# A change to a kernel

A Trainium2 kernel in raw Bass. Each change is traced through the code before it is run; then its result is given, and at the end why.

## The inputs

From the reference program:

~~~python
kernel_name = 'mk_metaformer_d1_conv_nchw256_r4_a75ec5'
_drawn_inputs = setup_inputs
def setup_inputs(seed: int=0):
    np.random.seed(seed)
    _w = jnp.asarray
    def _rec_inputs():
        import jax
        import jax.numpy as jnp
        _gk = jax.random.key(seed)
        x = 7.22e-05 + 1 * jax.random.normal(jax.random.fold_in(_gk, 1), (8, 64, 16, 16), jnp.float32)
        return x
    x = _rec_inputs()
    def _L0_conv_setup():
        import jax, jax.numpy as jnp
        import numpy as np
        key = jax.random.key(seed)
        ks = jax.random.split(key, 7)
        B, C, H, W = (8, 64, 16, 16)
        Ck, Cv, Co = (32, 32, 64)
        s = lambda fan_in: 1.0 / np.sqrt(fan_in)
        return {'x': jax.random.normal(ks[0], (B, C, H, W), dtype=jnp.float32), 'w_kq': jax.random.normal(ks[1], (Ck, C), dtype=jnp.float32) * s(C), 'b_kq': jax.random.normal(ks[2], (Ck,), dtype=jnp.float32) * s(C), 'w_v': jax.random.normal(ks[3], (Cv, C), dtype=jnp.float32) * s(C), 'b_v': jax.random.normal(ks[4], (Cv,), dtype=jnp.float32) * s(C), 'w_o': jax.random.normal(ks[5], (Co, Cv), dtype=jnp.float32) * s(Cv), 'b_o': jax.random.normal(ks[6], (Co,), dtype=jnp.float32) * s(Cv)}
    _L0_conv_all = _L0_conv_setup()
    _L0_conv_in = {k: v for k, v in _L0_conv_all.items() if k in ('w_kq', 'b_kq', 'w_v', 'b_v', 'w_o', 'b_o')}
    del _L0_conv_all
    def _L0_ffn_setup():
        import jax, jax.numpy as jnp
        import numpy as np
        N_EXPERTS = 8
        TOP_K = 2
        key = jax.random.key(seed)
        ks = jax.random.split(key, 5)
        B, T, C, E, H = (8, 512, 64, 8, 682)
        scale = 1.0 / np.sqrt(C)
        return {'x': jax.random.normal(ks[0], (B, T, C), dtype=jnp.float32), 'router_w': jax.random.normal(ks[1], (E, C), dtype=jnp.float32) * scale, 'w1': jax.random.normal(ks[2], (E, H, C), dtype=jnp.float32) * scale, 'w2': jax.random.normal(ks[3], (E, C, H), dtype=jnp.float32) * (1.0 / np.sqrt(H)), 'w3': jax.random.normal(ks[4], (E, H, C), dtype=jnp.float32) * scale}
    _L0_ffn_all = _L0_ffn_setup()
    _L0_ffn_in = {k: v for k, v in _L0_ffn_all.items() if k in ('router_w', 'w1', 'w2', 'w3')}
    del _L0_ffn_all
    return {'x': x, 'L0_conv_w_kq': _L0_conv_in['w_kq'], 'L0_conv_b_kq': _L0_conv_in['b_kq'], 'L0_conv_w_v': _L0_conv_in['w_v'], 'L0_conv_b_v': _L0_conv_in['b_v'], 'L0_conv_w_o': _L0_conv_in['w_o'], 'L0_conv_b_o': _L0_conv_in['b_o'], 'L0_ffn_router_w': _L0_ffn_in['router_w'], 'L0_ffn_w1': _L0_ffn_in['w1'], 'L0_ffn_w2': _L0_ffn_in['w2'], 'L0_ffn_w3': _L0_ffn_in['w3']}
def setup_inputs(seed=0):
    import zlib
    import numpy as np
    out = dict(_drawn_inputs(seed))
    spreads = {}
    factors = {'L0_conv_b_kq': 4.796}
    for name, (base, spread) in spreads.items():
        noise = np.random.default_rng([zlib.crc32(name.encode()), seed]).standard_normal(out[name].shape)
        drawn = base * np.exp(spread * noise) if base else spread * noise
        out[name] = jnp.asarray(drawn.astype(out[name].dtype))
    for name, factor in factors.items():
        out[name] = (out[name] * factor).astype(out[name].dtype)
    return out
~~~

## The kernel

This version passes the check below.

~~~python
from contextlib import ExitStack
import concourse.bass as bass
from concourse import mybir
F32 = mybir.dt.float32
F32R = mybir.dt.float32r
ALU = mybir.AluOpType
ACT = mybir.ActivationFunctionType
AX = mybir.AxisListType
B, C, N = 8, 64, 256
CK = 32
E, H = 8, 682
P = 128
TILES = B * N // P
BLK = 512
NBLK = B * N // BLK
TPB = BLK // P
BPB = BLK // N
PAIRS = E // 2
CHUNKS = -(-2 * H // P)
SEAM = H // P
SLOTS = SEAM + 1
PW = CHUNKS * P
STEPS = PAIRS * CHUNKS
LAG = 4
RING = 4
EPS = (1e-6, 1e-5)
ROT = 16
DVE_LO = (6, 11, 16, 22, 27, 33, 38)
def metaformer(nc, x_tok, projections, value_output, b_o, w1_t, w3_t, w2_t, out):
    with ExitStack() as ctx:
        def sb(name, shape, dt=F32):
            return ctx.enter_context(nc.sbuf_tensor(name, shape, dt))
        def sem(name):
            return ctx.enter_context(nc.semaphore(name))
        bank = [ctx.enter_context(nc.psum_tensor(f"bank{i}", [P, BLK], F32)) for i in range(8)]
        ident = sb("ident", [P, P])
        order_val = sb("order_val", [P, E])
        neg_half = sb("neg_half", [P, TILES])
        ones_row = sb("ones_row", [1, P])
        pick_gate = sb("pick_gate", [2 * E, E, P], F32R)
        fold = sb("fold", [P, C])
        w1_raw = sb("w1_raw", [P, 2, PW])
        w3_raw = sb("w3_raw", [P, 2, PW])
        w2_raw = sb("w2_raw", [P, 2, 2 * SLOTS, C])
        w1_split = sb("w1_split", [P, PAIRS, PW], F32R)
        w3_split = sb("w3_split", [P, PAIRS, PW], F32R)
        w2_split = sb("w2_split", [P, PAIRS * 2 * SLOTS, 2, C], F32R)
        proj = sb("proj", [P, CK + E + 1])
        wk = sb("wk", [P, P // CK, CK], F32R)
        vo = sb("vo", [CK, 3 * C + 1])
        bo = sb("bo", [1, C])
        wu = sb("wu", [P, C], F32R)
        router = sb("router", [P, E], F32R)
        x_sb = sb("x_sb", [P, TILES, C])
        x_bias = sb("x_bias", [P, TILES, C])
        t_sb = sb("t_sb", [P, TILES, C])
        tn = sb("tn", [P, 2, TPB, 2, C])
        parts = sb("parts", [P, 2, TILES, 6])
        moments = sb("moments", [P, 2, TILES, 2])
        variance = sb("variance", [P, 2, TILES])
        rstd = sb("rstd", [P, 2, TILES])
        t_hi = sb("t_hi", [P, NBLK * BLK], F32R)
        t_lo = sb("t_lo", [P, NBLK * BLK], F32R)
        tT = sb("tT", [C, NBLK * BLK])
        u_sb = sb("u_sb", [P, TILES, C + 1])
        neg_max = sb("neg_max", [P, B, 2])
        bias = sb("bias", [P, C])
        inv_sum = sb("inv_sum", [P, B, 2])
        logits = sb("logits", [P, TILES, E])
        probsT = sb("probsT", [P, 2, 2, N])
        small = sb("small", [P, 6, TILES])
        is_top = sb("is_top", [P, 2, TILES, E])
        rest = sb("rest", [P, TILES, E])
        expo = sb("expo", [P, TILES, E])
        picked = sb("picked", [P, TILES, E])
        t_stage = sb("t_stage", [P, TPB, 2, C])
        gates = sb("gates", [P, TILES, 2, E], F32R)
        gate_stage = sb("gate_stage", [P, TPB, 2 * E])
        gateT = sb("gateT", [2 * E, BLK], F32R)
        act_sb = sb("act_sb", [P, 2, BLK])
        hid = sb("hid", [P, RING, BLK])
        hid_hi = sb("hid_hi", [P, RING, BLK], F32R)
        hid_lo = sb("hid_lo", [P, RING, BLK], F32R)
        gate_b = sb("gate_b", [P, 2, BLK])
        gated = sb("gated", [P, BLK])
        acc = sb("acc", [P, BLK])
        x_hi = t_hi[:].rearrange("p (k n) -> p k n", n=BLK)
        x_lo = t_lo[:].rearrange("p (k n) -> p k n", n=BLK)
        probs = act_sb[:].rearrange("p r (i n) -> p r i n", n=N)
        kq_left, kq_right = hid_hi[:, 2:4, :], hid_lo[:, 2:4, :]
        xn = hid[:].rearrange("p r (t h c) -> p (r t) h c", h=2, c=C)
        wv, wo = vo[:, 0:2 * C], vo[:, 2 * C:3 * C]
        bk, bv = proj[:, CK + E:], vo[:, 3 * C:]
        x_loaded = [sem("x_loaded_first"), sem("x_loaded_rest")]
        consts_loaded = sem("consts_loaded")
        raw_loaded = [sem("raw_loaded0"), sem("raw_loaded1")]
        stored = sem("stored")
        consts_made = sem("consts_made")
        pool_step = sem("pool_step")
        dve_step = sem("dve_step")
        dve_consts = sem("dve_consts")
        moments_ready = sem("moments_ready")
        variance_ready = sem("variance_ready")
        rstd_ready = sem("rstd_ready")
        xn_ready = sem("xn_ready")
        xT_done, x_hi_ready, x_lo_ready = sem("xT_done"), sem("x_hi_ready"), sem("x_lo_ready")
        kq_done, kq_hi_ready, kq_lo_ready = sem("kq_done"), sem("kq_hi_ready"), sem("kq_lo_ready")
        kq_stacked = sem("kq_stacked")
        u_done, u_copied = sem("u_done"), sem("u_copied")
        wu_done, bias_done, bias_added = sem("wu_done"), sem("bias_done"), sem("bias_added")
        bias_copied = sem("bias_copied")
        sim_done = sem("sim_done")
        max_ready = sem("max_ready")
        probs_ready = sem("probs_ready")
        probsT_done = sem("probsT_done")
        probsT_copied = [sem("probsT_copied_dve"), sem("probsT_copied_act")]
        attn_done = sem("attn_done")
        sum_inverted = sem("sum_inverted")
        t_ready = sem("t_ready")
        tn_ready = sem("tn_ready")
        tnT_done = sem("tnT_done")
        hi_ready, lo_ready = sem("t_hi_ready"), sem("t_lo_ready")
        t_staged = sem("t_staged")
        tT_done, tT_copied = sem("tT_done"), sem("tT_copied")
        logits_done, logits_copied = sem("logits_done"), sem("logits_copied")
        shifted, exponents = sem("shifted"), sem("exponents")
        gates_ready = sem("gates_ready")
        w_hi_made, w_lo_made = sem("w_hi_made"), sem("w_lo_made")
        h1_done, h3_done = sem("h1_done"), sem("h3_done")
        silu_done = sem("silu_done")
        hid_done = sem("hid_done")
        hid_hi_made = sem("hid_hi_made")
        hid_lo_pool, hid_lo_dve = sem("hid_lo_pool"), sem("hid_lo_dve")
        hid_used = sem("hid_used")
        stage_copied = sem("stage_copied")
        gateT_done = sem("gateT_done")
        bank6_read = sem("bank6_read")
        spread_done, spread_copied = sem("spread_done"), sem("spread_copied")
        y_gated = sem("y_gated")
        acc_added = sem("acc_added")
        fold_done = sem("fold_done")
        S_BANK, PT_BANK, O_BANK, U_BANK = bank[0:2], bank[2:4], bank[4], bank[5]
        T_BANK, K_BANK = bank[6], bank[7]
        H1_BANK, H3_BANK, Y_BANK = bank[0:2], bank[2:4], bank[4:6]
        CONST_DMAS = 3
        RAW_DMAS = 5
        def tiles(k):
            return slice(TPB * k, TPB * (k + 1))
        def cols(k):
            return slice(BLK * k, BLK * (k + 1))
        def step_no(base, place):
            return base * STEPS + place
        def lo_wait(eng, base, place):
            blk, s = divmod(place, STEPS)
            n_dve = sum(d < s for d in DVE_LO)
            if s in DVE_LO:
                eng.wait_ge(hid_lo_dve, base * len(DVE_LO) + blk * len(DVE_LO) + n_dve + 1)
            else:
                n_pool = STEPS - len(DVE_LO)
                eng.wait_ge(hid_lo_pool, base * n_pool + blk * n_pool + s - n_dve + 1)
        FIRST = [CHUNKS * (e // 2) + SEAM * (e % 2) for e in range(E)]
        LAST = [f + SEAM for f in FIRST]
        ROUTE_AT = 4
        STAGE_AT = 8
        SPREAD_AT = {max(f + LAG, STAGE_AT + 3 + 2 * e + 2 * (e >= 2)): e for e, f in enumerate(FIRST)}
        SPREAD_COPY_AT = {at + 1: e for at, e in SPREAD_AT.items()}
        TRANSPOSE_T_AT = STAGE_AT + 7
        GATE_AT = {(l + LAG + 1 + (e == 1)) % STEPS: (e, (l + LAG + 1) // STEPS) for e, l in enumerate(LAST) if e}
        GATE_AT[STAGE_AT + 5] = (0, 0)
        FOLD_AT, RESULT_AT = STAGE_AT + 3, STAGE_AT + 4
        TAIL = RESULT_AT + 1
        def run_blocks(eng, tick):
            for place in range(ROT):
                tick(0, place, first=True, tail=False)
            with eng.Fori(0, NBLK - 1) as blk:
                for place in range(ROT, STEPS + ROT):
                    tick(blk, place, first=False, tail=False)
            for place in range(ROT, STEPS + TAIL):
                tick(NBLK - 1, place, first=False, tail=place >= STEPS)
        block = ctx.enter_context(nc.Block())
        @block.sync
        def _(sp):
            own = (tiles(0), slice(TPB, TILES))
            sp.dma_start(x_sb[:, own[0], :], x_tok[:, own[0], :]).then_inc(x_loaded[0], 16)
            sp.dma_start(proj[:], projections).then_inc(consts_loaded, 16)
            sp.dma_start(vo[:], value_output).then_inc(consts_loaded, 16)
            sp.dma_start(bo[:], b_o).then_inc(consts_loaded, 16)
            sp.dma_start(x_sb[:, own[1], :], x_tok[:, own[1], :]).then_inc(x_loaded[1], 16)
            for q in range(PAIRS):
                r = q % 2
                if q >= 2:
                    sp.wait_ge(w_lo_made, 3 * (q - 1))
                for raw, src in ((w1_raw, w1_t), (w3_raw, w3_t)):
                    for half in range(2):
                        sp.dma_start(raw[C * half:C * half + C, r, :], src[:, q, :]).then_inc(raw_loaded[r], 16)
                sp.dma_start(w2_raw[:, r, :, :], w2_t[:, q, :, :]).then_inc(raw_loaded[r], 16)
            with sp.Fori(0, NBLK - 1) as blk:
                sp.wait_ge(bank6_read, blk * 2 + 3)
                sp.dma_start(out[:, bass.ds(blk * BPB, BPB), :],
                             tT[:, bass.ds(blk * BLK, BLK)].rearrange("c (b n) -> c b n", n=N)).then_inc(stored, 16)
            sp.wait_ge(bank6_read, 2 * NBLK)
            sp.dma_start(out[:, BPB * (NBLK - 1):, :],
                         tT[:, cols(NBLK - 1)].rearrange("c (b n) -> c b n", n=N)).then_inc(stored, 16)
            sp.wait_ge(stored, 16 * NBLK)
        @block.gpsimd
        def _(pool):
            nc.gpsimd.memset(ident[:], 0.0).then_inc(pool_step, 1)
            nc.gpsimd.memset(neg_half[:], -0.5).then_inc(consts_made, 1)
            pool.wait_ge(pool_step, 1)
            nc.gpsimd.affine_select(out=ident[:], in_=ident[:], compare_op=ALU.not_equal, fill=1.0, base=0,
                                    pattern=[[-1, P]], channel_multiplier=1).then_inc(consts_made, 1)
            nc.gpsimd.iota(order_val[:], pattern=[[-1, E]], base=E, channel_multiplier=0, allow_small_or_imprecise_dtypes=True
                          ).then_inc(consts_made, 1)
            def inverse_deviation(norm, k):
                pool.wait_ge(moments_ready, NBLK * norm + k + 1)
                nc.gpsimd.tensor_scalar(variance[:, norm, tiles(k)], moments[:, norm, tiles(k), 1], EPS[norm], None,
                                        ALU.add).then_inc(variance_ready, 1)
                pool.wait_ge(variance_ready, NBLK * norm + k + 1)
                nc.gpsimd.tensor_tensor(rstd[:, norm, tiles(k)], variance[:, norm, tiles(k)], neg_half[:, tiles(k)],
                                        ALU.pow).then_inc(rstd_ready, 1)
            def split_low(q):
                r = q % 2
                pool.wait_ge(raw_loaded[r], 16 * RAW_DMAS * (q // 2 + 1))
                pool.wait_ge(rstd_ready, NBLK + q)
                pool.wait_ge(bias_added, 1)
                for i, (raw, split) in enumerate(((w1_raw, w1_split), (w3_raw, w3_split))):
                    pool.wait_ge(w_hi_made, 3 * q + i + 1)
                    lo = split[C:P, q, :]
                    nc.gpsimd.tensor_tensor(lo, raw[C:P, r, :], lo.bitcast(F32), ALU.subtract).then_inc(w_lo_made, 1)
                pool.wait_ge(w_hi_made, 3 * q + 3)
                pool.wait_ge(w_lo_made, 3 * q + 2)
                part = slice(2 * SLOTS * q, 2 * SLOTS * (q + 1))
                nc.gpsimd.tensor_tensor(w2_split[:, part, 1, :], w2_raw[:, r, :, :],
                                        w2_split[:, part, 0, :].bitcast(F32), ALU.subtract).then_inc(w_lo_made, 1)
            pool.wait_ge(consts_made, 3)
            for k in range(NBLK):
                inverse_deviation(0, k)
            pool.wait_ge(bias_copied, 1)
            nc.gpsimd.tensor_tensor(x_bias[:], x_sb[:], bias[:].unsqueeze(1).to_broadcast([P, TILES, C]),
                                    ALU.add).then_inc(bias_added, 1)
            split_low(0)
            for k in range(NBLK):
                inverse_deviation(1, k)
                if k + 1 < PAIRS:
                    split_low(k + 1)
            def tick(base, place, first, tail):
                s = place % STEPS
                if s in DVE_LO or tail:
                    return
                n = step_no(base, place)
                pool.wait_ge(hid_hi_made, n + 1)
                if not (first and place < RING):
                    pool.wait_ge(hid_used, n - RING + 1)
                nc.gpsimd.tensor_tensor(hid_lo[:, s % RING, :], hid[:, s % RING, :],
                                        hid_hi[:, s % RING, :].bitcast(F32), ALU.subtract).then_inc(hid_lo_pool, 1)
            run_blocks(pool, tick)
        @block.scalar
        def _(act):
            def x_high(k):
                act.wait_ge(xT_done, k + 1)
                nc.scalar.copy(x_hi[:, k, :], T_BANK[:]).then_inc(x_hi_ready, 1)
            def kq_high(k):
                act.wait_ge(kq_done, k + 1)
                if k >= 2:
                    act.wait_ge(sim_done, BPB * (k - 1))
                nc.scalar.activation(kq_left[:, k % 2, :], K_BANK[:], ACT.Identity, bias=bk).then_inc(kq_hi_ready, 1)
            def kq_stack(k):
                act.wait_ge(kq_lo_ready, k + 1)
                for part in range(P // CK):
                    rows, src = slice(CK * part, CK * (part + 1)), slice(2 * CK * (part % 2), 2 * CK * (part % 2) + CK)
                    nc.scalar.copy(kq_right[rows, k % 2, :], kq_left[src, k % 2, :]).then_inc(kq_stacked, 1)
            def u_copy(k):
                act.wait_ge(u_done, k + 1)
                nc.scalar.copy(u_sb[:, tiles(k), 0:C],
                               U_BANK[:, 0:TPB * C].rearrange("p (t c) -> p t c", c=C)).then_inc(u_copied, 1)
            def exponentials(b):
                act.wait_ge(max_ready, b + 1)
                if b >= 2:
                    act.wait_ge(probsT_done, b - 1)
                for i in range(2):
                    nc.scalar.activation(probs[:, b % 2, i, :], S_BANK[b % 2][:, N * i:N * (i + 1)], ACT.Exp,
                                         bias=neg_max[:, b, i:i + 1]).then_inc(probs_ready, 1)
            def probsT_copy(b):
                act.wait_ge(probsT_done, b + 1)
                if b >= 2:
                    act.wait_ge(attn_done, b - 1)
                nc.scalar.copy(probsT[:, b % 2, :, :], PT_BANK[b % 2][:]).then_inc(probsT_copied[1], 1)
            def t_high(k):
                act.wait_ge(tnT_done, k + 1)
                nc.scalar.copy(t_hi[:, cols(k)], T_BANK[:]).then_inc(hi_ready, 1)
            def split_high(q):
                r = q % 2
                act.wait_ge(raw_loaded[r], 16 * RAW_DMAS * (q // 2 + 1))
                nc.scalar.copy(w1_split[:, q, :], w1_raw[:, r, :]).then_inc(w_hi_made, 1)
                nc.scalar.copy(w3_split[:, q, :], w3_raw[:, r, :]).then_inc(w_hi_made, 1)
                nc.scalar.copy(w2_split[:, 2 * SLOTS * q:2 * SLOTS * (q + 1), 0, :],
                               w2_raw[:, r, :, :]).then_inc(w_hi_made, 1)
            x_high(0)
            act.wait_ge(consts_loaded, 16 * CONST_DMAS)
            kq_high(0)
            u_copy(0)
            kq_stack(0)
            x_high(1)
            exponentials(0)
            exponentials(1)
            kq_high(1)
            u_copy(1)
            kq_stack(1)
            split_high(0)
            for k in range(NBLK):
                probsT_copy(BPB * k + 1)
                if k + 1 < NBLK:
                    exponentials(BPB * (k + 1))
                    exponentials(BPB * (k + 1) + 1)
                if k + 2 < NBLK:
                    x_high(k + 2)
                if k >= 1:
                    t_high(k - 1)
                if k + 2 < NBLK:
                    kq_high(k + 2)
                    u_copy(k + 2)
                    kq_stack(k + 2)
                if k + 1 < PAIRS:
                    split_high(k + 1)
            def tick(base, place, first, tail):
                s = place % STEPS
                n = step_no(base, place)
                if not tail:
                    act.wait_ge(h1_done, n + 1)
                    if not (first and place < 2):
                        act.wait_ge(hid_done, n - 1)
                    nc.scalar.activation(act_sb[:, s % 2, :], H1_BANK[s % 2][:], ACT.Silu).then_inc(silu_done, 1)
                if place >= 1 and place <= STEPS or not tail and not (first and place == 0):
                    r = (s - 1) % RING
                    act.wait_ge(hid_done, n)
                    if not (first and place < RING + 1):
                        act.wait_ge(hid_used, n - RING)
                    nc.scalar.copy(hid_hi[:, r, :], hid[:, r, :]).then_inc(hid_hi_made, 1)
                if first and place == ROUTE_AT - 2:
                    t_high(NBLK - 1)
                if first and place == ROUTE_AT:
                    act.wait_ge(shifted, 1)
                    nc.scalar.activation(expo[:], picked[:], ACT.Exp).then_inc(exponents, 1)
                if s == TRANSPOSE_T_AT + 1 and not tail:
                    act.wait_ge(tT_done, base + place // STEPS + 1)
                    nc.scalar.copy(tT[:, bass.ds((base + place // STEPS) * BLK, BLK)],
                                   bank[7][0:C, :]).then_inc(tT_copied, 1)
                if s in SPREAD_COPY_AT and not tail:
                    e = SPREAD_COPY_AT[s]
                    ee = base * E + E * (place // STEPS) + e
                    act.wait_ge(spread_done, ee + 1)
                    if not (first and e < 2):
                        act.wait_ge(y_gated, ee - 1)
                    nc.scalar.copy(gate_b[:, e % 2, :], bank[7][:]).then_inc(spread_copied, 1)
            run_blocks(act, tick)
        @block.vector
        def _(dve):
            steps = [0]
            def chain(ins):
                steps[0] += 1
                ins.then_inc(dve_step, 1)
                dve.wait_ge(dve_step, steps[0])
            def statistics(norm, k, src):
                for t in range(TPB * k, TPB * (k + 1)):
                    ins = nc.vector.bn_stats(parts[:, norm, t, :], src[:, t, :])
                chain(ins)
                for t in range(TPB * k, TPB * (k + 1)):
                    ins = nc.vector.bn_aggr(moments[:, norm, t, :], parts[:, norm, t, :])
                ins.then_inc(moments_ready, 1)
            def normalise(norm, k, src, dst, done):
                dve.wait_ge(rstd_ready, NBLK * norm + k + 1)
                for t in range(TPB):
                    tile = TPB * k + t
                    ins = nc.vector.tensor_scalar(dst[:, t, :, :], src[:, tile:tile + 1, :].to_broadcast([P, 2, C]),
                                                  moments[:, norm, tile, 0:1], rstd[:, norm, tile:tile + 1],
                                                  ALU.subtract, ALU.mult)
                ins.then_inc(done, 1)
            def normalise_x(k):
                normalise(0, k, x_sb, xn[:, tiles(k), :, :], xn_ready)
            def t_statistics(k):
                dve.wait_ge(t_ready, TPB * (k + 1))
                statistics(1, k, t_sb)
            def normalise_t(k):
                if k >= 2:
                    dve.wait_ge(tnT_done, k - 1)
                normalise(1, k, t_sb, tn[:, k % 2, :, :, :], tn_ready)
            def x_low(k):
                dve.wait_ge(x_hi_ready, k + 1)
                nc.vector.tensor_tensor(x_lo[:, k, :], T_BANK[:], x_hi[:, k, :].bitcast(F32),
                                        ALU.subtract).then_inc(x_lo_ready, 1)
            def kq_low(k):
                dve.wait_ge(kq_hi_ready, k + 1)
                if k >= 2:
                    dve.wait_ge(sim_done, BPB * (k - 1))
                low = kq_left[2 * CK:P, k % 2, :]
                nc.vector.scalar_tensor_tensor(out=low, in0=K_BANK[2 * CK:P, :], scalar=bk[2 * CK:P],
                                               in1=low.bitcast(F32), op0=ALU.add,
                                               op1=ALU.subtract).then_inc(kq_lo_ready, 1)
            def row_max(b):
                dve.wait_ge(sim_done, b + 1)
                nc.vector.tensor_reduce(neg_max[:, b, :], S_BANK[b % 2][:].rearrange("p (i n) -> p i n", n=N),
                                        AX.X, ALU.max, negate=True).then_inc(max_ready, 1)
            def probsT_copy(b):
                dve.wait_ge(probsT_done, b + 1)
                if b >= 2:
                    dve.wait_ge(attn_done, b - 1)
                nc.vector.tensor_copy(probsT[:, b % 2, :, :], PT_BANK[b % 2][:].rearrange("p (j n) -> p j n", n=N)
                                      ).then_inc(probsT_copied[0], 1)
            def residual(b):
                at = (b % BPB) * 2 * (C + 1)
                o = O_BANK[:, at:at + 2 * (C + 1)].rearrange("p (i c) -> p i c", c=C + 1)
                dve.wait_ge(attn_done, BPB * (b // BPB + 1))
                if b == 0:
                    dve.wait_ge(bias_added, 1)
                nc.vector.reciprocal(inv_sum[:, b, :], o[:, :, C]).then_inc(sum_inverted, 1)
                dve.wait_ge(sum_inverted, b + 1)
                for i in range(2):
                    nc.vector.scalar_tensor_tensor(out=t_sb[:, 2 * b + i, :], in0=o[:, i, 0:C],
                                                   scalar=inv_sum[:, b, i:i + 1], in1=x_bias[:, 2 * b + i, :],
                                                   op0=ALU.mult, op1=ALU.add).then_inc(t_ready, 1)
            def t_low(k):
                dve.wait_ge(hi_ready, k + 1)
                nc.vector.tensor_tensor(t_lo[:, cols(k)], T_BANK[:], t_hi[:, cols(k)].bitcast(F32),
                                        ALU.subtract).then_inc(lo_ready, 1)
            def logits_copy(k):
                dve.wait_ge(logits_done, k + 1)
                nc.vector.tensor_copy(logits[:, tiles(k), :],
                                      K_BANK[:, 0:TPB * E].rearrange("p (t e) -> p t e", e=E)
                                      ).then_inc(logits_copied, 1)
            top, code, total, chosen, share, second = (small[:, i, :] for i in range(6))
            def per_e(v):
                return v.unsqueeze(2).to_broadcast([P, TILES, E])
            def largest(scores, value, mask):
                chain(nc.vector.tensor_tensor(mask, scores, per_e(value), ALU.is_equal))
                chain(nc.vector.tensor_tensor(mask, mask, order_val[:].unsqueeze(1).to_broadcast([P, TILES, E]),
                                              ALU.mult))
                chain(nc.vector.tensor_reduce(code, mask, AX.X, ALU.max))
                chain(nc.vector.tensor_tensor(mask, mask, per_e(code), ALU.is_equal))
            def route(part):
                if part == 0:
                    largest(logits[:], top, is_top[:, 0])
                if part == 1:
                    chain(nc.vector.scalar_tensor_tensor(out=rest[:], in0=is_top[:, 0], scalar=-3e38, in1=logits[:],
                                                         op0=ALU.mult, op1=ALU.add))
                    chain(nc.vector.tensor_reduce(second, rest[:], AX.X, ALU.max))
                if part == 2:
                    largest(rest[:], second, is_top[:, 1])
                if part == 3:
                    chain(nc.vector.tensor_tensor(is_top[:, 0], is_top[:, 0], is_top[:, 1], ALU.add))
                    dve.wait_ge(exponents, 1)
                    chain(nc.vector.tensor_tensor(picked[:], is_top[:, 0], expo[:], ALU.mult))
                if part == 4:
                    nc.vector.tensor_reduce(chosen, picked[:], AX.X, ALU.add).then_inc(dve_step, 1)
                    steps[0] += 1
                    chain(nc.vector.tensor_reduce(total, expo[:], AX.X, ALU.add))
                    chain(nc.vector.scalar_tensor_tensor(out=share, in0=total, scalar=1e-9, in1=chosen,
                                                         op0=ALU.mult, op1=ALU.add))
                    chain(nc.vector.reciprocal(share, share))
                if part == 5:
                    chain(nc.vector.tensor_tensor(picked[:], picked[:], per_e(share), ALU.mult))
                    chain(nc.vector.tensor_copy(gates[:, :, 0, :], picked[:]))
                    nc.vector.tensor_tensor(gates[:, :, 1, :], picked[:], gates[:, :, 0, :].bitcast(F32),
                                            ALU.subtract).then_inc(gates_ready, 1)
                    dve.wait_ge(gates_ready, 1)
            nc.vector.memset(ones_row[:], 1.0).then_inc(dve_consts, 1)
            nc.vector.memset(u_sb[:, :, C:C + 1], 1.0).then_inc(dve_consts, 1)
            dve.wait_ge(x_loaded[0], 16)
            statistics(0, 0, x_sb)
            dve.wait_ge(consts_loaded, 16 * CONST_DMAS)
            for whole, split in ((proj[:, 0:CK].unsqueeze(1).to_broadcast([P, P // CK, CK]), wk),
                                 (proj[:, CK:CK + E], router)):
                chain(nc.vector.tensor_copy(split[:], whole))
                nc.vector.tensor_tensor(split[C:P], whole[C:P], split[C:P].bitcast(F32),
                                        ALU.subtract).then_inc(dve_consts, 1)
            normalise_x(0)
            dve.wait_ge(wu_done, 1)
            chain(nc.vector.tensor_copy(wu[:], bank[0][:, 0:C]))
            nc.vector.tensor_tensor(wu[C:P, :], bank[0][C:P, 0:C], wu[C:P, :].bitcast(F32),
                                    ALU.subtract).then_inc(dve_consts, 1)
            dve.wait_ge(bias_done, 1)
            nc.vector.tensor_copy(bias[:], bank[1][:, 0:C]).then_inc(bias_copied, 1)
            x_low(0)
            dve.wait_ge(x_loaded[1], 16)
            for k in range(1, NBLK):
                statistics(0, k, x_sb)
            kq_low(0)
            normalise_x(1)
            row_max(0)
            row_max(1)
            x_low(1)
            dve.wait_ge(consts_made, 3)
            nc.vector.tensor_tensor(pick_gate[:], ident[0:2 * E, 0:E].unsqueeze(2).to_broadcast([2 * E, E, P]),
                                    ident[0:2 * E, E:2 * E].unsqueeze(2).to_broadcast([2 * E, E, P]),
                                    ALU.add).then_inc(dve_consts, 1)
            nc.vector.tensor_tensor(fold[:], ident[:, 0:C], ident[:, C:P], ALU.add).then_inc(dve_consts, 1)
            kq_low(1)
            normalise_x(2)
            for k in range(NBLK):
                probsT_copy(BPB * k)
                if k + 1 < NBLK:
                    row_max(BPB * (k + 1))
                    row_max(BPB * (k + 1) + 1)
                if k + 2 < NBLK:
                    x_low(k + 2)
                residual(BPB * k)
                residual(BPB * k + 1)
                t_statistics(k)
                if k >= 1:
                    t_low(k - 1)
                if k + 2 < NBLK:
                    kq_low(k + 2)
                if k + 3 < NBLK:
                    normalise_x(k + 3)
                if k + 1 < NBLK:
                    normalise_t(k)
                if k >= 1:
                    logits_copy(k - 1)
            def last_block(place):
                if place == 0:
                    normalise_t(NBLK - 1)
                if place == ROUTE_AT - 2:
                    t_low(NBLK - 1)
                if place == ROUTE_AT - 1:
                    logits_copy(NBLK - 1)
                    dve.wait_ge(logits_copied, NBLK)
                    chain(nc.vector.tensor_reduce(top, logits[:], AX.X, ALU.max))
                    nc.vector.tensor_tensor(picked[:], logits[:], per_e(top), ALU.subtract).then_inc(shifted, 1)
                for part in {ROUTE_AT: (0, 1), ROUTE_AT + 1: (2,), ROUTE_AT + 2: (3, 4), ROUTE_AT + 3: (5,)}.get(place, ()):
                    route(part)
            def tick(base, place, first, tail):
                blk, s = divmod(place, STEPS)
                n = step_no(base, place)
                if s == STAGE_AT and not tail:
                    if not first:
                        dve.wait_ge(gateT_done, base + blk)
                    nc.vector.tensor_copy(gate_stage[:].rearrange("p t (h e) -> p t h e", e=E),
                                          gates[:, bass.ds((base + blk) * TPB, TPB), :, :].bitcast(F32)
                                          ).then_inc(stage_copied, 1)
                if not tail:
                    dve.wait_ge(silu_done, n + 1)
                    dve.wait_ge(h3_done, n + 1)
                    if not (first and place < RING):
                        dve.wait_ge(hid_hi_made, n - RING + 1)
                        lo_wait(dve, base, place - RING)
                    nc.vector.tensor_tensor(hid[:, s % RING, :], H3_BANK[s % 2][:], act_sb[:, s % 2, :],
                                            ALU.mult).then_inc(hid_done, 1)
                if first:
                    last_block(place)
                if s == STAGE_AT + 2 and not tail:
                    dve.wait_ge(gateT_done, base + blk + 1)
                    if not first:
                        dve.wait_ge(spread_done, (base + blk) * E)
                    nc.vector.tensor_copy(gateT[:], bank[6][0:2 * E, :]).then_inc(bank6_read, 1)
                if s == TRANSPOSE_T_AT - 2 and not tail:
                    if not first:
                        dve.wait_ge(tT_done, base + blk)
                    nc.vector.tensor_copy(t_stage[:], t_sb[:, bass.ds((base + blk) * TPB, TPB), :].unsqueeze(2)
                                          .to_broadcast([P, TPB, 2, C])).then_inc(t_staged, 1)
                s2 = (s - 2) % STEPS
                if s2 in DVE_LO and not (first and place < 2) and place - 2 < (STEPS if tail else 2 * STEPS):
                    dve.wait_ge(hid_hi_made, n - 1)
                    if not (first and place - 2 < RING):
                        dve.wait_ge(hid_used, n - 2 - RING + 1)
                    nc.vector.tensor_tensor(hid_lo[:, s2 % RING, :], hid[:, s2 % RING, :],
                                            hid_hi[:, s2 % RING, :].bitcast(F32), ALU.subtract
                                            ).then_inc(hid_lo_dve, 1)
                if s in GATE_AT:
                    e, late = GATE_AT[s]
                    of = blk - late
                    if of >= 0 and not (tail and of > 0):
                        ee = base * E + of * E + e
                        dve.wait_ge(hid_used, step_no(base, of * STEPS + LAST[e]) + 1)
                        dve.wait_ge(spread_copied, ee + 1)
                        if e == 0:
                            if not first:
                                dve.wait_ge(fold_done, base + of)
                            nc.vector.tensor_tensor(acc[:], Y_BANK[e % 2][:], gate_b[:, e % 2, :],
                                                    ALU.mult).then_inc(y_gated, 1)
                        else:
                            if e > 1:
                                dve.wait_ge(acc_added, (base + of) * (E - 1) + e - 1)
                            nc.vector.tensor_tensor(gated[:], Y_BANK[e % 2][:], gate_b[:, e % 2, :],
                                                    ALU.mult).then_inc(y_gated, 1)
                            dve.wait_ge(y_gated, ee + 1)
                            nc.vector.tensor_tensor(acc[:], acc[:], gated[:], ALU.add).then_inc(acc_added, 1)
                if s == RESULT_AT and not first and not (tail and blk == 0):
                    dve.wait_ge(fold_done, base + blk)
                    dve.wait_ge(tT_copied, base + blk)
                    res = tT[:, bass.ds((base + blk - 1) * BLK, BLK)]
                    nc.vector.tensor_tensor(res, bank[6][0:C, :], res, ALU.add).then_inc(bank6_read, 1)
            run_blocks(dve, tick)
        @block.tensor
        def _(pe):
            def transpose_x(k):
                pe.wait_ge(xn_ready, k + 1)
                if k >= 1:
                    pe.wait_ge(x_lo_ready, k)
                for t in range(TPB):
                    ins = nc.tensor.transpose(T_BANK[:, P * t:P * (t + 1)], xn[:, TPB * k + t, :, :], ident[:])
                ins.then_inc(xT_done, 1)
            def key_query(k):
                pe.wait_ge(x_hi_ready, k + 1)
                if k >= 1:
                    pe.wait_ge(kq_lo_ready, k)
                nc.tensor.matmul(K_BANK[:], wk[:], x_hi[:, k, :], start=True, stop=False)
                pe.wait_ge(x_lo_ready, k + 1)
                nc.tensor.matmul(K_BANK[:], wk[:], x_lo[:, k, :], start=False, stop=True).then_inc(kq_done, 1)
            def value_out(k):
                if k >= 1:
                    pe.wait_ge(u_copied, k)
                for t in range(TPB):
                    for part, ends in ((x_hi, (True, False)), (x_lo, (False, True))):
                        ins = nc.tensor.matmul(U_BANK[:, C * t:C * (t + 1)], part[:, k, P * t:P * (t + 1)],
                                               wu[:], start=ends[0], stop=ends[1])
                ins.then_inc(u_done, 1)
            def similarity(b):
                k, i0 = b // BPB, N * (b % BPB)
                pe.wait_ge(kq_stacked, P // CK * (k + 1))
                if b >= 2:
                    pe.wait_ge(probs_ready, 2 * (b - 1))
                for i in range(2):
                    ins = nc.tensor.matmul(S_BANK[b % 2][:, N * i:N * (i + 1)],
                                           kq_left[:, k % 2, i0 + P * i:i0 + P * (i + 1)],
                                           kq_right[:, k % 2, i0:i0 + N], start=True, stop=True)
                ins.then_inc(sim_done, 1)
            def transpose_probs(b):
                pe.wait_ge(probs_ready, 2 * (b + 1))
                if b >= 2:
                    pe.wait_ge(probsT_copied[b % 2], b // 2)
                for i in range(2):
                    for j in range(2):
                        ins = nc.tensor.transpose(PT_BANK[b % 2][:, N * j + P * i:N * j + P * (i + 1)],
                                                  probs[:, b % 2, i, P * j:P * (j + 1)], ident[:])
                ins.then_inc(probsT_done, 1)
            def attend(b):
                at = (b % BPB) * 2 * (C + 1)
                pe.wait_ge(probsT_copied[b % 2], b // 2 + 1)
                pe.wait_ge(u_copied, b // BPB + 1)
                if b >= 2:
                    pe.wait_ge(t_ready, TPB * (b // BPB))
                for i in range(2):
                    for j in range(2):
                        ins = nc.tensor.matmul(O_BANK[:, at + (C + 1) * i:at + (C + 1) * (i + 1)],
                                               probsT[:, b % 2, j, P * i:P * (i + 1)], u_sb[:, 2 * b + j, :],
                                               start=(j == 0), stop=(j == 1))
                ins.then_inc(attn_done, 1)
            def transpose_t(k):
                pe.wait_ge(tn_ready, k + 1)
                pe.wait_ge(x_lo_ready, NBLK)
                if k >= 1:
                    pe.wait_ge(lo_ready, k)
                for t in range(TPB):
                    ins = nc.tensor.transpose(T_BANK[:, P * t:P * (t + 1)], tn[:, k % 2, t, :, :], ident[:])
                ins.then_inc(tnT_done, 1)
            def route(k):
                pe.wait_ge(lo_ready, k + 1)
                pe.wait_ge(kq_lo_ready, NBLK)
                if k >= 1:
                    pe.wait_ge(logits_copied, k)
                for t in range(TPB):
                    own = slice(BLK * k + P * t, BLK * k + P * (t + 1))
                    for part, ends in ((t_hi, (True, False)), (t_lo, (False, True))):
                        ins = nc.tensor.matmul(K_BANK[:, E * t:E * (t + 1)], part[:, own], router[:],
                                               start=ends[0], stop=ends[1])
                ins.then_inc(logits_done, 1)
            pe.wait_ge(consts_loaded, 16 * CONST_DMAS)
            pe.wait_ge(consts_made, 3)
            pe.wait_ge(dve_consts, 2)
            nc.tensor.matmul(bank[0][:, 0:C], wv, wo, start=True, stop=True).then_inc(wu_done, 1)
            nc.tensor.matmul(bank[1][:, 0:C], bv.to_broadcast([CK, P]), wo, start=True, stop=False)
            nc.tensor.matmul(bank[1][:, 0:C], ones_row[:], bo[:], start=False, stop=True).then_inc(bias_done, 1)
            transpose_x(0)
            pe.wait_ge(dve_consts, 5)
            key_query(0)
            value_out(0)
            pe.wait_ge(bias_copied, 1)
            similarity(0)
            similarity(1)
            transpose_x(1)
            key_query(1)
            value_out(1)
            for k in range(NBLK):
                transpose_probs(BPB * k)
                transpose_probs(BPB * k + 1)
                if k + 1 < NBLK:
                    similarity(BPB * (k + 1))
                    similarity(BPB * (k + 1) + 1)
                if k + 2 < NBLK:
                    transpose_x(k + 2)
                attend(BPB * k)
                attend(BPB * k + 1)
                if k >= 1:
                    transpose_t(k - 1)
                if k + 2 < NBLK:
                    key_query(k + 2)
                    value_out(k + 2)
                if k >= 1:
                    route(k - 1)
            def up(base, place, first):
                blk, s = divmod(place, STEPS)
                n = step_no(base, place)
                q, j = divmod(s, CHUNKS)
                if place < STEPS and j == 0 and (first or base is NBLK - 1 or True):
                    pe.wait_ge(w_hi_made, 3 * (q + 1))
                    pe.wait_ge(w_lo_made, 3 * (q + 1))
                own = bass.ds((base + blk) * BLK, BLK)
                for split, banks, freed, done in ((w1_split, H1_BANK, silu_done, h1_done),
                                                  (w3_split, H3_BANK, hid_done, h3_done)):
                    w = split[:, q, P * j:P * (j + 1)]
                    if not (first and place < 2):
                        pe.wait_ge(freed, n - 1)
                    nc.tensor.matmul(banks[s % 2][:], w, t_hi[:, own], start=True, stop=False)
                    nc.tensor.matmul(banks[s % 2][:], w, t_lo[:, own], start=False, stop=True).then_inc(done, 1)
            def down(base, place, first):
                blk, s = divmod(place, STEPS)
                q, j = divmod(s, CHUNKS)
                pe.wait_ge(hid_hi_made, step_no(base, place) + 1)
                lo_wait(pe, base, place)
                slots = ([(0, j)] if j <= SEAM else []) + ([(1, j - SEAM)] if j >= SEAM else [])
                for side, slot in slots:
                    if slot == 0 and not (first and q == 0):
                        pe.wait_ge(y_gated, (base + blk) * E + 2 * q + side - 1)
                    w = w2_split[:, 2 * SLOTS * q + SLOTS * side + slot, :, :]
                    nc.tensor.matmul(Y_BANK[side][:], w, hid_hi[:, s % RING, :], start=(slot == 0), stop=False)
                    ins = nc.tensor.matmul(Y_BANK[side][:], w, hid_lo[:, s % RING, :], start=False,
                                           stop=(slot == SEAM))
                ins.then_inc(hid_used, 1)
            def tick(base, place, first, tail):
                blk, s = divmod(place, STEPS)
                if not tail:
                    up(base, place, first)
                if first and place == ROUTE_AT - 3:
                    transpose_t(NBLK - 1)
                if first and place == ROUTE_AT - 1:
                    route(NBLK - 1)
                if s == STAGE_AT + 1 and not tail:
                    pe.wait_ge(stage_copied, base + blk + 1)
                    if not first:
                        pe.wait_ge(bank6_read, (base + blk) * 2 - 1)
                    for t in range(TPB):
                        ins = nc.tensor.transpose(bank[6][0:2 * E, P * t:P * (t + 1)], gate_stage[:, t, :], ident[:])
                    ins.then_inc(gateT_done, 1)
                if s == TRANSPOSE_T_AT and not tail:
                    pe.wait_ge(t_staged, base + blk + 1)
                    pe.wait_ge(spread_copied, (base + blk) * E + 2)
                    for t in range(TPB):
                        ins = nc.tensor.transpose(bank[7][:, P * t:P * (t + 1)], t_stage[:, t, :, :], ident[:])
                    ins.then_inc(tT_done, 1)
                if place >= LAG and (not tail or place - LAG < STEPS):
                    down(base, place - LAG, first)
                if s in SPREAD_AT and not tail:
                    e = SPREAD_AT[s]
                    ee = base * E + blk * E + e
                    if e == 0:
                        pe.wait_ge(bank6_read, 1 if first else (base + blk) * 2)
                    if e == 2:
                        pe.wait_ge(tT_copied, base + blk + 1)
                    if not (first and e == 0):
                        pe.wait_ge(spread_copied, ee)
                    nc.tensor.matmul(bank[7][:], pick_gate[:, e, :], gateT[:], start=True,
                                     stop=True).then_inc(spread_done, 1)
                if s == FOLD_AT and not first and not (tail and blk == 0):
                    pe.wait_ge(acc_added, (base + blk) * (E - 1))
                    pe.wait_ge(bank6_read, (base + blk) * 2 - (1 if tail else 0))
                    nc.tensor.matmul(bank[6][0:C, :], fold[:], acc[:], start=True, stop=True).then_inc(fold_done, 1)
            pe.wait_ge(dve_consts, 7)
            run_blocks(pe, tick)
def kernel(**inputs):
    import numpy as np
    import concourse.bacc as bacc
    from concourse.bass_utils import run_bass_kernel_spmd
    a = {k: np.asarray(v) for k, v in inputs.items()}
    def experts(w):
        w = w.reshape(PAIRS, 2 * H, C).transpose(2, 0, 1)
        return np.concatenate([w, np.zeros((C, PAIRS, PW - 2 * H), w.dtype)], axis=2)
    w2 = np.zeros((PAIRS, 2, SLOTS * P, C), a["L0_ffn_w2"].dtype)
    rows = a["L0_ffn_w2"].transpose(0, 2, 1).reshape(PAIRS, 2, H, C)
    w2[:, 0, 0:H] = rows[:, 0]
    at = H - SEAM * P
    w2[:, 1, at:at + H] = rows[:, 1]
    arrays = {
        "x_tok": a["x"].reshape(B, C, N // P, P).transpose(3, 0, 2, 1).reshape(P, TILES, C),
        "projections": np.concatenate([np.tile(a["L0_conv_w_kq"].T, (2, 1)), np.tile(a["L0_ffn_router_w"].T, (2, 1)),
                                       np.tile(a["L0_conv_b_kq"], P // CK)[:, None]], axis=1),
        "value_output": np.concatenate([a["L0_conv_w_v"], a["L0_conv_w_v"], a["L0_conv_w_o"].T,
                                        a["L0_conv_b_v"][:, None]], axis=1),
        "b_o": a["L0_conv_b_o"][None],
        "w1_t": experts(a["L0_ffn_w1"]),
        "w3_t": experts(a["L0_ffn_w3"]),
        "w2_t": w2.reshape(PAIRS, 2 * SLOTS, P, C).transpose(2, 0, 1, 3),
    }
    arrays = {k: np.ascontiguousarray(v) for k, v in arrays.items()}
    nc = bacc.Bacc("TRN2", target_bir_lowering=False, num_devices=1)
    args = [nc.dram_tensor(k, v.shape, F32, kind="ExternalInput").ap() for k, v in arrays.items()]
    out = nc.dram_tensor("out", (B, C, N), F32, kind="ExternalOutput").ap()
    metaformer(nc, *args, out.rearrange("b c n -> c b n"))
    got = run_bass_kernel_spmd(nc, [arrays], core_ids=[0]).results[0]["out"]
    return got.reshape(B, C, 16, 16)
~~~

## The check

Each version is built for the chip and then run in the instruction-level simulator with its race detector on. The run must end, and the outputs must be finite and agree with the reference within bounds. A version can fail by a data race, a semaphore race, a deadlock, NaN or inf, wrong values, a read of memory that it has not written, or a refusal by the build. The simulator fills memory that was never written with NaN and refuses most reads of bytes that still belong to an earlier tile.

## Change 1, to the kernel above

~~~diff
--- before.py
+++ after.py
@@ -105,7 +105,7 @@
         xn_ready = sem("xn_ready")
         xT_done, x_hi_ready, x_lo_ready = sem("xT_done"), sem("x_hi_ready"), sem("x_lo_ready")
         kq_done, kq_hi_ready, kq_lo_ready = sem("kq_done"), sem("kq_hi_ready"), sem("kq_lo_ready")
-        kq_stacked = sem("kq_stacked")
+        kq_stacked = [sem("kq_stacked_act"), sem("kq_stacked_dve")]
         u_done, u_copied = sem("u_done"), sem("u_copied")
         wu_done, bias_done, bias_added = sem("wu_done"), sem("bias_done"), sem("bias_added")
         bias_copied = sem("bias_copied")
@@ -265,10 +265,8 @@
                     act.wait_ge(sim_done, BPB * (k - 1))
                 nc.scalar.activation(kq_left[:, k % 2, :], K_BANK[:], ACT.Identity, bias=bk).then_inc(kq_hi_ready, 1)
             def kq_stack(k):
-                act.wait_ge(kq_lo_ready, k + 1)
-                for part in range(P // CK):
-                    rows, src = slice(CK * part, CK * (part + 1)), slice(2 * CK * (part % 2), 2 * CK * (part % 2) + CK)
-                    nc.scalar.copy(kq_right[rows, k % 2, :], kq_left[src, k % 2, :]).then_inc(kq_stacked, 1)
+                for rows in (slice(0, CK), slice(2 * CK, 3 * CK)):
+                    nc.scalar.copy(kq_right[rows, k % 2, :], kq_left[0:CK, k % 2, :]).then_inc(kq_stacked[0], 1)
             def u_copy(k):
                 act.wait_ge(u_done, k + 1)
                 nc.scalar.copy(u_sb[:, tiles(k), 0:C],
@@ -300,13 +298,13 @@
             kq_high(0)
             u_copy(0)
             kq_stack(0)
+            split_high(0)
             x_high(1)
             exponentials(0)
             exponentials(1)
             kq_high(1)
             u_copy(1)
             kq_stack(1)
-            split_high(0)
             for k in range(NBLK):
                 probsT_copy(BPB * k + 1)
                 if k + 1 < NBLK:
@@ -314,14 +312,14 @@
                     exponentials(BPB * (k + 1) + 1)
                 if k + 2 < NBLK:
                     x_high(k + 2)
-                if k >= 1:
-                    t_high(k - 1)
+                if k + 1 < PAIRS:
+                    split_high(k + 1)
                 if k + 2 < NBLK:
                     kq_high(k + 2)
                     u_copy(k + 2)
                     kq_stack(k + 2)
-                if k + 1 < PAIRS:
-                    split_high(k + 1)
+                if k >= 1:
+                    t_high(k - 1)
             def tick(base, place, first, tail):
                 s = place % STEPS
                 n = step_no(base, place)
@@ -396,6 +394,10 @@
                 nc.vector.scalar_tensor_tensor(out=low, in0=K_BANK[2 * CK:P, :], scalar=bk[2 * CK:P],
                                                in1=low.bitcast(F32), op0=ALU.add,
                                                op1=ALU.subtract).then_inc(kq_lo_ready, 1)
+                dve.wait_ge(kq_lo_ready, k + 1)
+                for rows in (slice(CK, 2 * CK), slice(3 * CK, P)):
+                    nc.vector.tensor_copy(kq_right[rows, k % 2, :], kq_left[2 * CK:3 * CK, k % 2, :]
+                                          ).then_inc(kq_stacked[1], 1)
             def row_max(b):
                 dve.wait_ge(sim_done, b + 1)
                 nc.vector.tensor_reduce(neg_max[:, b, :], S_BANK[b % 2][:].rearrange("p (i n) -> p i n", n=N),
@@ -505,10 +507,10 @@
                 residual(BPB * k)
                 residual(BPB * k + 1)
                 t_statistics(k)
-                if k >= 1:
-                    t_low(k - 1)
                 if k + 2 < NBLK:
                     kq_low(k + 2)
+                if k >= 1:
+                    t_low(k - 1)
                 if k + 3 < NBLK:
                     normalise_x(k + 3)
                 if k + 1 < NBLK:
@@ -615,7 +617,8 @@
                 ins.then_inc(u_done, 1)
             def similarity(b):
                 k, i0 = b // BPB, N * (b % BPB)
-                pe.wait_ge(kq_stacked, P // CK * (k + 1))
+                pe.wait_ge(kq_stacked[0], 2 * (k + 1))
+                pe.wait_ge(kq_stacked[1], 2 * (k + 1))
                 if b >= 2:
                     pe.wait_ge(probs_ready, 2 * (b - 1))
                 for i in range(2):
@@ -689,11 +692,11 @@
                     transpose_x(k + 2)
                 attend(BPB * k)
                 attend(BPB * k + 1)
-                if k >= 1:
-                    transpose_t(k - 1)
                 if k + 2 < NBLK:
                     key_query(k + 2)
                     value_out(k + 2)
+                if k >= 1:
+                    transpose_t(k - 1)
                 if k >= 1:
                     route(k - 1)
             def up(base, place, first):
~~~

### Trace

1. The hunks in order.
 - The semaphore `kq_stacked` becomes a list of two, one for ACT and one for DVE.
 - ACT `kq_stack(k)` loses `act.wait_ge(kq_lo_ready, k + 1)` and keeps two copies, into `kq_right` rows 0:32 and 64:96 from `kq_left[0:CK]`.
 - `split_high(0)` moves ahead of `x_high(1)`.
 - In the ACT loop `split_high(k + 1)` goes before `kq_high(k + 2)`, and `t_high(k - 1)` goes last.
 - DVE `kq_low(k)` gains a wait on its own `kq_lo_ready` and two copies into rows 32:64 and 96:128 from `kq_left[64:96]`.
 - In the DVE loop `kq_low(k + 2)` precedes `t_low(k - 1)`.
 - PE `similarity` waits on both semaphores.
 - In the PE loop `transpose_t(k - 1)` follows `key_query` and `value_out`.

2. Semaphore counts. Each k gives two ACT increments of `kq_stacked[0]` and two DVE increments of `kq_stacked[1]`. `similarity(b)` waits for `2 * (k + 1)` on each: 2 at b=0,1, then 4 at b=2,3, and 8 at b=6,7. Each semaphore has one incrementing engine, so different increments cannot meet one wait. The counts agree.

3. Values. The old loop used source `2 * CK * (part % 2)`: rows 0:32 for parts 0 and 2, rows 64:96 for parts 1 and 3. The new ACT copies fill parts 0 and 2 from 0:32, and the DVE copies fill parts 1 and 3 from 64:96. The mapping is unchanged and all 128 rows are covered. Shapes are [32, 512] on both sides, in SBUF, with start partitions 0, 32, 64 and 96. A DVE copy has one tensor input, and no DVE instruction in this kernel has two SBUF tensor inputs that start in different quadrants, so the hang rule for such inputs does not arise.

4. The DVE half of `kq_low(k)`. The writer of `kq_left[64:128]` is the `scalar_tensor_tensor` that increments `kq_lo_ready`. The next line is `dve.wait_ge(kq_lo_ready, k + 1)`, and the copies follow. The producer's completion is therefore observed before the read. This closes for k=0, 1, 2 and 3, with values 1, 2, 3 and 4.

5. The ACT half. Which wait orders the read of `kq_left[0:CK, k % 2, :]` after its write?
 - The writer is `nc.scalar.activation(kq_left[:, k % 2, :], K_BANK[:], ACT.Identity, bias=bk).then_inc(kq_hi_ready, 1)`, on ACT.
 - The reader is `nc.scalar.copy(kq_right[rows, k % 2, :], kq_left[0:CK, k % 2, :])`, also on ACT, with no wait in `kq_stack`.
 - Formerly the wait on `kq_lo_ready` covered it: DVE increments that only after `dve.wait_ge(kq_hi_ready, k + 1)`. That chain was the self-ordering as well as the DVE-to-ACT ordering.
 - The removal looks sound because the ACT copies no longer touch DVE's rows, but the ACT-to-ACT dependency remains.

6. Does anything between them supply the ordering indirectly? The ACT sequence for k=0 is `kq_high(0)`, `u_copy(0)`, `kq_stack(0)`.
 - `u_copy(0)` waits `u_done >= 1`. PE raises it in `value_out(0)`, whose data come from `x_hi`, `x_lo` and `wu`; at k=0 it has no wait of its own.
 - `key_query(0)` before it waits `x_hi_ready` 1 and `x_lo_ready` 1, neither raised after `kq_high(0)`. So `u_done` can reach 1 before `kq_hi_ready` does.
 - For k=1, `key_query(1)` waits `kq_lo_ready >= 1`, which proves only `kq_high(0)` complete. `value_out(1)` waits `u_copied >= 1`, whose `u_copy(0)` also predates `kq_high(1)`.
 - For k=3, `key_query(3)` waits `kq_lo_ready >= 3`, proving `kq_high(2)`, and `value_out(3)` waits `u_copied >= 3`. `kq_high(3)` is not covered.
 No path of waits leads from `kq_hi_ready` value k+1 to the copies at any k.

7. Is queue order on ACT enough? The Trainium skill's VectorE page says a pipeline drain does not make a same-engine read-after-write safe, and mentions a ScalarE accumulator output read stale by the next operation. It also says that on DVE one intervening operation removes the stale read; here `u_copy` intervenes on ACT. So silicon may return right bytes, but that is timing and no semaphore order. The code elsewhere treats such pairs as needing a wait: `dve.wait_ge(sum_inverted, b + 1)` after its own reciprocal, `chain`, and `pool.wait_ge(variance_ready, ...)`. Step 4's new wait does the same for the other half. The read in `kq_stack` is unordered, first met at k=0.

8. Overwrites of `kq_right` and `kq_left`. At k=2, slot 0 is rewritten. `kq_high(2)` waits `sim_done >= 2`, so `similarity(0)` and `similarity(1)` are finished, and PE had waited for both `kq_stacked` semaphores at 2 before them. Thus the old copies are also finished reading `kq_left`. DVE's `kq_low(2)` has the same `sim_done` wait. At k=3 the value is 4. These write-after-read pairs are ordered.

9. The later alias. `hid_hi[:, 2:4]` and `hid_lo[:, 2:4]` reuse these bytes in `run_blocks`. ACT's copy into slot 2 of `hid_hi` comes after `act.wait_ge(hid_done, n)`, and DVE's `hid_done` work comes after all row maxima, which waited on `sim_done` 8. That closes the reuse of both arrays for `hid_hi`; Pool's writes to `hid_lo` follow `hid_hi_made`.

10. Could `split_high` moving earlier make a cycle?
 - `split_high(0)` needs only q=0 DMAs, and `split_high(1)` q=1 DMAs; neither has a wait in front of it.
 - `split_high(2)` at k=1 needs q=2 loads, which wait `w_lo_made >= 3`. Pool's `split_low(0)` needs `w_hi_made` 3, `bias_added` and `rstd_ready` 4. DVE's statistics for all four x blocks precede its loop, so this proceeds.
 - `split_high(3)` at k=2 needs `w_lo_made >= 6`, hence `rstd_ready` 5 and `moments_ready` 5, from `t_statistics(0)` on DVE's k=0 trip. That depends on `attend(0)` and `attend(1)`, long issued.
 No cycle.

11. T_BANK and K_BANK after the moves. At k=1, PE issues `transpose_x(3)`, the attends, `key_query(3)`, `value_out(3)`, `transpose_t(0)`, `route(0)`. `transpose_t(0)` waits `x_lo_ready >= 4`, reached by DVE's `x_low(3)` earlier in its trip. ACT does `kq_high(3)`, then `t_high(0)`; DVE does `kq_low(3)`, then `t_low(0)`; all three engines agree in order. `route(0)` waits `kq_lo_ready >= 4`, so K_BANK's last K reads are done. At k=2 and k=3 the kq calls vanish and only t work remains. No deadlock and no bank overlap.

12. Weighing. Counts, values, reuse and the reordered loops hold. One fault stands: ACT reads `kq_left[0:32]` written by its own activation with no completion wait, on every k. The race detector should meet it at k=0, before any values are compared. The doubt is whether the detector counts a same-engine ACT pair separated by `u_copy`; the care taken over self-waits elsewhere suggests that it does. The forecast is a data race.

Verdict before the run: it fails with a data race (chance of passing: 14 in 100).

### Result

The version failed with a data race.

~~~text
RaceCondition: Single-core race (core 0)
READ(hid_hi) without proper synchronization with prior op WRITE(hid_hi) which is Activation instruction #2, but this READ is only synchronized with Activation instructions through #1.
Prior Instruction I-516 : ACT Activation wait:S[kq_done]>=1 out=[dt.float32r@hid_hi_set+1024:[[2048, 128], [1, 512]]] in=[dt.float32@bank7_set:[[512, 128], [1, 512]], dt.float32@proj_set+40:[[41, 128], [1, 1]], 1, 0] func=ActivationFunctionType.Identity  update:S[kq_hi_ready]++1
Current Instruction I-519 : ACT TensorCopy out=[dt.float32r@hid_lo_set+1024:[[2048, 32], [1, 512]]] in=[dt.float32r@hid_hi_set+1024:[[2048, 32], [1, 512]]]  update:S[kq_stacked_act]++1
~~~

## Trying a fix

Steps 5 and 6 found this. I-516 is `kq_high(0)`, Activation #2, writing `kq_left` inside `hid_hi`. I-519 is the first copy of `kq_stack(0)`, reading its 32 rows while synchronized only through #1. A wait for `kq_hi_ready` at `k + 1` supplies the order.

~~~diff
--- before.py
+++ after.py
@@ -266,4 +266,5 @@
                 nc.scalar.activation(kq_left[:, k % 2, :], K_BANK[:], ACT.Identity, bias=bk).then_inc(kq_hi_ready, 1)
             def kq_stack(k):
+                act.wait_ge(kq_hi_ready, k + 1)
                 for rows in (slice(0, CK), slice(2 * CK, 3 * CK)):
                     nc.scalar.copy(kq_right[rows, k % 2, :], kq_left[0:CK, k % 2, :]).then_inc(kq_stacked[0], 1)
~~~

`kq_high(k)` raises `kq_hi_ready` once per k and precedes `kq_stack(k)` on ACT, so the wait covers the producing write for k = 0 to 3 and cannot form a cycle. Both copies follow it, and ACT still does not wait for DVE's low half. The remaining risk is a race in the reordered loops that the early stop hid; the reuse waits and bank orders recount correctly, so a pass is likely. Chance of passing: 92 in 100.

The patched version passed the check.

The run confirms that waiting for `kq_hi_ready` at `k + 1` cures the fault, and no race appeared in the reordered loops; the patched version was not run on a chip. The wait supplies the missing order, for it counts the writer's own completion. The split of the copies and all the moves stay.

## Why change 1 failed

The deciding rule, that ACT queue order does not order a read after an earlier ACT write, comes from the message. Before the change `act.wait_ge(kq_lo_ready, k + 1)` protected the copies, through DVE's own wait for `kq_hi_ready`. The Trainium skill (VectorE page) reports stale same-engine reads, a ScalarE accumulator output among them, and says one intervening DVE operation removes the stale read. Here `u_copy` intervenes on ACT, so harm on a chip is unclear (not run).

The trace in hindsight. Steps 5 and 6 decided it: step 5 found the lost wait, and step 6 showed that `u_done` proves nothing about `kq_high(0)`. Recounted: `kq_stacked` reaches 2, 4, 6 and 8 on each semaphore, the `sim_done` waits are 2 and 4, and `split_low(1)` needs `rstd_ready` 5; all agree with the code. The result settles the doubt in step 12: the detector does count the ACT pair although `u_copy` stands between. The pass of the patched version fits the findings on counts, reuse and reordered loops in steps 2, 8, 10 and 11. Step 7's remark on silicon stays open.

To carry over. When work is split between engines and a cross-engine wait is dropped as no longer needed, check whether that wait also ordered the remaining reader behind its own engine's earlier write, and trace what each remaining wait proves complete.
